# A change to a kernel

A Trainium2 kernel in raw Bass. Each change is traced through the code before it is run; then its result is given, and at the end why.

## The inputs

From the reference program:

~~~python
kernel_name = 'mk_audio_tower_d1_tok_audfeat768_r4_e9f6dd'
~~~

The reference program's inputs, by name, type and shape:

~~~text
x: float32 [8, 1024, 192]
L0_tok_w: float32 [192, 1]
L0_tok_b: float32 [1]
L0_attn_Wq: float32 [4, 192, 192]
L0_attn_bq: float32 [4, 192]
L0_attn_Wk: float32 [4, 192, 192]
L0_attn_bk: float32 [4, 192]
L0_attn_Wv: float32 [4, 192, 192]
L0_attn_bv: float32 [4, 192]
L0_attn_Wc: float32 [4, 192, 192]
L0_attn_bc: float32 [4, 192]
L0_attn_Wo: float32 [4, 192, 192]
L0_attn_bo: float32 [4, 192]
L0_attn_g1: float32 [4, 192]
L0_attn_b1: float32 [4, 192]
L0_attn_Wi: float32 [4, 192, 768]
L0_attn_bi: float32 [4, 768]
L0_attn_Wo2: float32 [4, 768, 192]
L0_attn_bo2: float32 [4, 192]
L0_attn_g2: float32 [4, 192]
L0_attn_b2: float32 [4, 192]
L0_ffn_enc_w: float32 [192, 64]
L0_ffn_enc_b: float32 [64]
L0_ffn_sw_w: float32 [64, 8]
L0_ffn_sw_b: float32 [8]
L0_ffn_w1: float32 [8, 192, 64]
L0_ffn_b1: float32 [8, 64]
L0_ffn_w2: float32 [8, 64, 192]
L0_ffn_b2: float32 [8, 192]
~~~

## The kernel

This version passes the check below. Parts that the changes do not touch are left out, as marked.

~~~python
import itertools
import math
from contextlib import ExitStack
import concourse.bass as bass
from concourse import mybir
ALU = mybir.AluOpType
ACT = mybir.ActivationFunctionType
F32 = mybir.dt.float32
F32R = mybir.dt.float32r
I32 = mybir.dt.int32
AX = mybir.AxisListType
B, N, D = 8, 1024, 192
KEEP = int(round(N * 0.7))
L, H, DH = 4, 12, 16
F = 768
R, E = 64, 8
LN_EPS, BLOCK_EPS = 1e-5, 1e-12
T = 6
P = 120
S = T * P
HALF = S // 2
# ... lines 22 to 24 left out
XT = N // 128
COS, DOT = 0, 1
GROUPS, GH = 3, 4
SPANS = GROUPS * 2
STEPS = L * B
SLOTS = STEPS + B
PARTS = 2
Q_PARTS = (0, 0, 1)
K_PARTS = (0, 1, 0)
KQ = len(Q_PARTS) * DH
ROWS = KQ + PARTS
PAIRS, LANE = H // 2, 64
DIAGONAL = 1.0 - math.exp(-1.0)
MAX_TILES = H * T * 2
LAST = (KEEP - 1) // T
FULL = KEEP - LAST * T
# ... lines 41 to 43 left out
class Tally:
    def __init__(self, sem, before=0):
        self.sem, self.before, self.count = sem, before, 0
    def add(self, instruction, by=1):
        instruction.then_inc(self.sem, by)
        self.count += by
        return self.before + self.count
    def now(self):
        return self.before + self.count
class Ring:
    def __init__(self, depth, before=0, bank=0):
        self.depth, self.before, self.bank, self.count = depth, before, bank, 0
    def take(self):
        k = self.count
        self.count += 1
        return (self.bank + k) % self.depth, self.before + k + 1
# ... lines 60 to 70 left out
def sort_tokens(nc, x, tok_w, tok_b, scores_d, sorted_d, state_d):
    with ExitStack() as ctx:
        sb = lambda name, shape, dt=F32: ctx.enter_context(nc.sbuf_tensor("so_" + name, shape, dt))
        sem = lambda name: ctx.enter_context(nc.semaphore("so_" + name))
# ... lines 75 to 82 left out
        before = sb("before", [128, 128])
# ... lines 84 to 88 left out
        kept_x = sb("kept", [P, B, T * D])
# ... lines 90 to 106 left out
        kept_loaded = sem("kept_loaded")
# ... lines 108 to 117 left out
        def _(sp):
# ... lines 119 to 126 left out
            sp.dma_start(score_row[:], scores_d.rearrange("a b -> (a b)").partition_broadcast(128)).then_inc(row_loaded, 16)
            def store(b):
                sp.wait_ge(normed, T * (b + 1))
                sp.dma_start(state_d[STEPS + b].rearrange("(p t) d -> p (t d)", t=T), kept_x[:, b, :]).then_inc(stored, 16)
# ... lines 131 to 138 stand in the diff
            for b in range(B - 3, B):
                store(b)
            sp.wait_ge(stored, 16 * B)
        @block.gpsimd
        def _(pool_e):
# ... lines 144 to 147 left out
            for b in range(B):
                nc.gpsimd.memset(first_row[:, b * XT:(b + 1) * XT], float(b * N)).then_inc(consts, 1)
# ... lines 150 to 159 left out
            for b in range(B):
                pool_e.wait_ge(ranked, b + 1)
                for t in range(XT):
                    k = b * XT + t
                    nc.gpsimd.indirect_dma_start(
                        out=sorted_d, out_offset=bass.IndirectOffsetOnAxis(ap=place[:, k:k + 1], axis=0),
# ... lines 166 to 176 left out
        def _(dve):
            nc.vector.memset(counts[:], 0.0).then_inc(vec, 1)
            for i in range(2):
                tiles = slice(i * B * XT // 2, (i + 1) * B * XT // 2)
                dve.wait_ge(x_loaded[i], 16 * (B // 2 + (2 if i == 0 else 0)))
                nc.vector.tensor_tensor(prod[:, tiles, :], x_all[:, tiles, :],
                                        w_bc[:, None, :].broadcast_to([128, B * XT // 2, D]), ALU.mult).then_inc(vec, 1)
                dve.wait_ge(vec, 2 * i + 2)
                nc.vector.tensor_reduce(score[:, tiles], prod[:, tiles, :], AX.X, ALU.add).then_inc(vec, 1)
# ... lines 186 to 192 left out
            def rank_batch(b, before_ops):
                done = Tally(vec, before_ops)
                row = b * N
                def spare():
                    if done.count >= JUNKS:
                        dve.wait_ge(vec, done.now() - JUNKS + 1)
                    return junk[:, done.count % JUNKS, :]
                for t in range(XT):
# ... lines 201 to 204 left out
                    done.add(nc.vector.tensor_scalar(spare()[:, 0:N - 128 * t],
                                                     score_row[:, bass.ds(row + 128 * t, N - 128 * t)], s, 0.0,
# ... lines 207 to 211 left out
                done.add(nc.vector.tensor_reduce(rank[:], counts[:], AX.X, ALU.add))
                dve.wait_ge(vec, done.now())
                nc.vector.tensor_tensor(place[:, bass.ds(b * XT, XT)], rank[:], first_row[:, bass.ds(b * XT, XT)],
                                        ALU.add).then_inc(ranked, 1)
                dve.wait_ge(ranked, b + 1)
# ... lines 217 to 223 stand in the diff
                combine_stats(nc, dve, done, stats, mean_var, mean_gap, D).then_inc(moments, 1)
                dve.wait_ge(moments, b + 1)
                assert done.count == NORM_OPS
            def norm_rows(b):
# ... lines 228 to 232 left out
            def rows_of(b, t):
                return kept_x[:, bass.ds(b, 1), t * D:(t + 1) * D].rearrange("p a d -> p (a d)")
# ... lines 235 to 243 left out
                row_moments(b, B * RANK_OPS + b * NORM_OPS + START)
                norm_rows(b)
KINDS_SLOTS = SPANS * T
STEP_TILES = 2 * KINDS_SLOTS
# ... lines 248 to 256 stand in the diff
PROJ_TILES = ((0, 1), (2,))
HIDDEN_AT = {22: 0, 24: 1, 26: 2, 28: 3, 32: 4, 34: 5}
GELU_AT = KINDS_SLOTS + 1
MLP_OUT_AT = {40: 0, 42: 1, 46: 2, 48: 3, 52: 4, 58: 5}
X_TURNED_AT, C_TURNED_AT = 0, 56
QUERY_AT = {2: 0, 4: 1}
KEY_AT = {14: 0, 16: 1}
# ... lines 264 to 274 stand in the diff
    names = [("x", n, c) for c in range(DC) if at == X_TURNED_AT]
    names += [("q", n, 2 * QUERY_AT[at] + half) for half in range(2) if at in QUERY_AT]
    names += [("k", n, 2 * KEY_AT[at] + half) for half in range(2) if at in KEY_AT]
# ... lines 278 to 282 left out
    names += [("mid", n, c) for c in range(DC) if at == MID_TURNED_AT]
    names += [("hid", n, 2 * HIDDEN_AT[at] + half) for half in range(2) if at in HIDDEN_AT]
    return names + [("mlp", n, MLP_OUT_AT[at]) for _ in range(at in MLP_OUT_AT)]
# ... lines 286 to 298 stand in the diff
                if at % T == 2 and n * STEP_SPANS + at // T:
                    yield "out", n * STEP_SPANS + at // T - 1
                if n:
                    yield from tail_names(n - 1, at)
                if n + 1 < STEPS:
                    yield from projection_names(n + 1, at)
    yield "out", STEPS * STEP_SPANS - 1
    for at in range(STEP_TILES):
        yield from tail_names(STEPS - 1, at)
BANKS = 3
JOB = {name: i for i, name in enumerate(job_names())}
N_PROJ, N_MLP, N_NORM = 2 * 4 + 4, 2 * 4 + 6, 2
N_STACK = 2 * 2 * len(Q_PARTS)
N_MAX = 2 * PARTS
START_OPS = 5
def layers(nc, w, parts_d, state_d):
    with ExitStack() as ctx:
        sb = lambda name, shape, dt=F32: ctx.enter_context(nc.sbuf_tensor("la_" + name, shape, dt))
        sem = lambda name: ctx.enter_context(nc.semaphore("la_" + name))
        q_stack = sb("q_stack", [LANE + ROWS, PAIRS, S], F32R)
        k_stack = sb("k_stack", [LANE + ROWS, PAIRS, S], F32R)
        c_stack = sb("c_stack", [LANE + KQ, PAIRS, S], F32R)
        d_stack = sb("d_stack", [LANE + KQ, PAIRS, S], F32R)
        prob = sb("prob", [P, 3, GH, HALF])
        resid = sb("resid", [P, T, D])
        x1 = sb("x1", [P, T, D])
        xT = sb("xT", [2 * LANE, DC, HALF])
        featT = sb("featT", [2 * LANE, DC, HALF])
        ctxt, mid = (sb(n, [P, T // 2, DC, 2 * LANE]) for n in ("ctx", "mid"))
        partial = sb("partial", [P, 3, GH * DH])
        hid = sb("hid", [128, FM, S])
# ... lines 330 to 332 left out
        o_sb = sb("o_sb", [128, HALF])
        opT = sb("opT", [128, MT * S])
        part = [sb(f"part{i}", [DM, MT, S], F32R) for i in range(PARTS)]
# ... lines 336 to 346 left out
        neg_max = sb("neg_max", [P, GROUPS, 2, T * GH])
# ... lines 348 to 356 left out
        score_ps = ctx.enter_context(nc.psum_tensor("la_score", [128, GH, 512], F32))
        out_ps = ctx.enter_context(nc.psum_tensor("la_out", [128, 512], F32))
        job_ps = ctx.enter_context(nc.psum_tensor("la_job", [128, BANKS, 512], F32))
        x_in = c_tok[:, :, :].rearrange("p t d -> p (t d)").rearrange("p (t c f) -> p t c f", c=DC, f=2 * LANE)
# ... lines 361 to 368 left out
        qk_loaded = [sem(f"qk_loaded{g}") for g in range(GROUPS)]
        c_loaded = [sem(f"c_loaded{g}") for g in range(GROUPS)]
        m_loaded = [sem(f"m_loaded{g}") for g in range(GROUPS)]
        parts_stored = sem("parts_stored")
        x_stored = sem("x_stored")
        scores_ready = sem("scores_ready")
        exp_done = sem("exp_done")
        pv_done = sem("pv_done")
        o_copied = sem("o_copied")
        bank_full = sem("bank_full")
        bank_free = [sem(f"bank_free{i}") for i in range(BANKS)]
# ... lines 380 to 393 left out
        ctx_ready = sem("ctx_ready")
        c_taken = sem("c_taken")
        squared = sem("squared")
        summed = sem("summed")
        c_unit = sem("c_unit")
        gelu_done = sem("gelu_done")
        pool = sem("pool")
        block = ctx.enter_context(nc.Block())
        def slot_of_input(n):
            return STEPS + n if n < B else n - B
        def layer_of(n):
            return n // B
        def bank_of(name):
            return JOB[name] % BANKS
        def full(engine, *name):
            engine.wait_ge(bank_full, JOB[name] + 1)
            return bank_of(name)
        def freed(engine, *name):
            engine.wait_ge(bank_free[bank_of(name)], JOB[name] // BANKS + 1)
        @block.sync
        def _(sp):
            def load_input(n):
                rows = state_d[slot_of_input(n)].rearrange("(p l t) (c d) -> l p (t c) d", l=2, t=T // 2, d=LANE)
                for half in range(2):
                    sp.dma_start(x_in.rearrange("p t c f -> p (t c) f")[:, :, half * LANE:(half + 1) * LANE], rows[half]
                                 ).then_inc(x_loaded, 16)
            def load_projection(y):
                for dst, src in (
                        *((tile[lane:lane + LANE], w[name][y].rearrange("(k p) n -> p k n", p=LANE))
                          for tile, name in ((wq, "Wq"), (wk, "Wk"), (wcv[:, :, 0:D], "Wc"), (wcv[:, :, D:2 * D], "Wv"))
                          for lane in (0, LANE)),
# ... lines 425 to 432 left out
            def load_mlp(y):
                for dst, src in (
                        (bo[:], w["bo"][y].partition_broadcast(P)),
                        *((tile[lane:lane + LANE], w[name][y].rearrange("(k p) n -> p k n", p=LANE))
                          for tile, name in ((wo, "Wo"), (wi, "Wi")) for lane in (0, LANE)),
# ... lines 438 to 447 left out
            def store_result(n):
                sp.wait_ge(x_out, n + 1)
                sp.dma_start(state_d[n].rearrange("(p t) d -> p t d", t=T), x1[:]).then_inc(x_stored, 16)
            def store_parts(operand, count):
                sp.wait_ge(low_ready, count)
# ... lines 453 to 455 left out
            def load_stack(stack, operand, order, g, loaded):
                pairs = slice(g * GH // 2, (g + 1) * GH // 2)
                for i, p in enumerate(order):
                    for lane in range(2):
                        first = lane * LANE + i * DH
# ... lines 461 to 469 left out
            def load_max(n, g):
                for half in range(2):
                    freed(sp, "turn", n, g, half)
                for i in range(PARTS):
                    for lane in range(2):
                        row = lane * LANE + KQ + i
                        sp.dma_start(q_stack[row:row + 1, g * GH // 2:(g + 1) * GH // 2, :].bitcast(F32),
                                     maxT[i][lane * GH // 2:(lane + 1) * GH // 2, :].bitcast(F32)
                                     ).then_inc(m_loaded[g], 16)
            load_input(0)
# ... lines 480 to 489 left out
            for g in range(GROUPS):
                load_c(g)
            for i in range(4):
                freed(sp, "c", 0, i)
            load_input(1)
            for n in range(STEPS):
                sp.wait_ge(scores_ready, n * STEP_UNITS + 1)
                load_qk(2)
                load_max(n, 0)
                if n + 1 < STEPS:
                    for g in range(GROUPS):
                        sp.wait_ge(qk_loaded[g], 16 * N_STACK * (n + 1))
# ... lines 502 to 504 left out
                if (n + 2) % B == 0 and n + 2 < STEPS:
                    for t in range(T):
                        freed(sp, "cv", n + 1, t)
                    load_projection(layer_of(n + 2))
                if n + 1 < STEPS:
                    sp.wait_ge(parts_stored, 16 * PARTS * (3 * n + 5))
                    sp.wait_ge(scores_ready, n * STEP_UNITS + STEP_UNITS // 2 + 2 * 2 * T)
                    load_qk(0)
                load_max(n, 2)
# ... lines 514 to 531 stand in the diff
                load_residual(n)
                if n and n % B == 0:
                    load_mlp(layer_of(n))
                if n:
# ... lines 536 to 539 left out
            sp.wait_ge(x_stored, 16 * STEPS)
        @block.tensor
        def _(pe):
            def mm(out, a, b, start=True, stop=True):
                return nc.tensor.matmul(out, a, b, start=start, stop=stop)
            done = Tally(bank_full)
            def take(*name):
                i = JOB[name]
                assert i >= done.count
                if i >= BANKS:
                    pe.wait_ge(bank_free[i % BANKS], i // BANKS)
                return i % BANKS
            def turn_features(name, n, src):
                for c in range(DC):
                    bank = take(name, n, c)
# ... lines 555 to 557 left out
            def turn_operand(n, src):
                for i in range(4):
                    m, half = divmod(i, 2)
                    bank = take("c", n, i)
# ... lines 562 to 565 left out
            def both_lanes(names, product, parts=1):
                banks = [take(*name) for name in names]
# ... lines 568 to 576 left out
            def project_t(name, n, weights, m):
                both_lanes([(name, n, 2 * m + half) for half in range(2)], lambda i, c, half, lane, bank: mm(
                    job_ps[0:DM, bank, 0:HALF], weights[lane, c, m * DM:(m + 1) * DM], xT[lane, c, :], c == 0, c == DC - 1))
            def scores(n, at, pair):
                kind, rest = divmod(at, KINDS_SLOTS)
                gh, kt = divmod(rest, T)
                g, half = divmod(gh, 2)
                unit = n * STEP_UNITS + 2 * at + pair
                if unit >= 2:
                    pe.wait_ge(exp_done, unit - 1)
                if pair == 0 and at % (2 * T) == 0:
                    if kind == COS:
                        pe.wait_ge(c_loaded[g], 16 * N_STACK * (n + 1))
                    else:
                        pe.wait_ge(m_loaded[g], 16 * N_MAX * (n + 1))
                ks, qs, rows = (d_stack, c_stack, KQ) if kind == COS else (k_stack, q_stack, ROWS)
                for j in (2 * pair, 2 * pair + 1):
                    lane, h = j % 2 * LANE, (g * GH + j) // 2
                    last = mm(score_ps[0:P, j, 0:HALF], ks[lane:lane + rows, h, kt * P:(kt + 1) * P],
                              qs[lane:lane + rows, h, half * HALF:(half + 1) * HALF])
                last.then_inc(scores_ready, 1)
            def values(n, at):
                gh, kt = at % KINDS_SLOTS // T, at % T
                g = gh // 2
                pe.wait_ge(exp_done, n * STEP_UNITS + 2 * at + 2)
                span = n * STEP_SPANS + at // T
                if kt == 0 and span:
                    pe.wait_ge(o_copied, span)
                if at < KINDS_SLOTS and at % (2 * T) == 0:
                    pe.wait_ge(v_ready, GROUPS * n + g + 1)
                rows = kept(kt)
                for j in range(GH):
                    last = mm(out_ps[32 * j:32 * j + 32, 0:HALF], v_aug[0:rows, kt, g * GH + j, :],
                              prob[0:rows, kt % 3, j, :], kt == 0, kt == T - 1)
                last.then_inc(pv_done, 1)
            def turn_out(span):
                bank = take("out", span)
                pe.wait_ge(o_copied, span + 1)
                for t in range(3):
                    last = nc.tensor.transpose(job_ps[0:P, bank, t * 128:(t + 1) * 128], o_sb[:, t * P:(t + 1) * P], ident[:])
                done.add(last)
# ... lines 618 to 632 stand in the diff
                    bank = take("turn", n, g, half)
                    for t in range(3):
                        tile = half * 3 + t
                        last = nc.tensor.transpose(job_ps[0:T * H, bank, t * P:(t + 1) * P],
# ... lines 637 to 639 left out
            def output_projection(n, i):
                tiles = PROJ_TILES[i]
                both_lanes([("proj", n, i, half) for half in range(2)], lambda i, c, half, lane, bank: mm(
                    job_ps[0:P, bank, i * D:(i + 1) * D], featT[lane, c, tiles[i] * P:(tiles[i] + 1) * P], wo[lane, c, :],
                    c == 0, c == DC - 1), len(tiles))
            def mlp_in(n, m):
                both_lanes([("hid", n, 2 * m + half) for half in range(2)], lambda i, c, half, lane, bank: mm(
                    job_ps[:, bank, 0:HALF], wi[lane, c, m * 128:(m + 1) * 128], featT[lane, c, :], c == 0, c == DC - 1))
            def mlp_out(n, t):
                if t == 0:
                    pe.wait_ge(gelu_done, n + 1)
                bank = take("mlp", n, t)
                for k in range(FM):
                    last = mm(job_ps[0:P, bank, 0:D], hid[:, k, t * P:(t + 1) * P], wo2[:, k, :], k == 0, k == FM - 1)
                done.add(last)
            def tail_jobs(n, at):
# ... lines 656 to 658 left out
                if at in PROJ_AT:
                    if PROJ_AT[at] == 0:
                        pe.wait_ge(mlp_loaded, 16 * N_MLP * (layer_of(n) + 1))
                        for c in range(DC):
                            freed(pe, "ctx", n, c)
# ... lines 664 to 667 left out
                if at in HIDDEN_AT:
                    if HIDDEN_AT[at] == 0:
                        for c in range(DC):
                            freed(pe, "mid", n, c)
# ... lines 672 to 674 left out
            def projection_jobs(n, at):
# ... lines 676 to 678 left out
                if at in QUERY_AT:
                    if QUERY_AT[at] == 0:
                        pe.wait_ge(proj_loaded, 16 * N_PROJ * (layer_of(n) + 1))
                        for c in range(DC):
                            freed(pe, "x", n, c)
# ... lines 684 to 687 left out
                    project_cv(n, t)
                if at == C_TURNED_AT:
                    pe.wait_ge(c_unit, n + 1)
                    turn_operand(n, c_tok)
# ... lines 692 to 698 stand in the diff
                    scores(n, first, 0)
                    maxima(n, first)
                    scores(n, first, 1)
                    if n or first:
# ... lines 703 to 710 stand in the diff
                        if at % T == 2 and n * STEP_SPANS + at // T:
                            turn_out(n * STEP_SPANS + at // T - 1)
                        if n:
# ... lines 714 to 719 stand in the diff
            for at in range(STEP_TILES):
                tail_jobs(STEPS - 1, at)
            assert done.count == len(JOB)
        @block.scalar
        def _(act):
            def copy_turned(name, n, dst, scale=1.0, bias=0.0):
                for c in range(0, DC, 2):
                    bank = full(act, name, n, c)
                    nc.scalar.activation(dst[:, c, :], job_ps[:, bank, 0:HALF], ACT.Identity,
                                         scale=scale if isinstance(scale, float) else scale[:, c:c + 1],
                                         bias=bias if isinstance(bias, float) else bias[:, c:c + 1]
                                         ).then_inc(bank_free[bank], 1)
            def take_operand(name, n, m, bias):
                bank = full(act, name, n, 2 * m + 1)
                nc.scalar.activation(opT_view[:, m, HALF:S], job_ps[0:DM, bank, 0:HALF], ACT.Identity,
                                     bias=bias[:, m:m + 1]).then_inc(bank_free[bank], 1)
            def take_hidden(n, m):
                bank = full(act, "hid", n, 2 * m + 1)
                nc.scalar.activation(hid[:, m, HALF:S], job_ps[:, bank, 0:HALF], ACT.Identity,
                                     bias=bi_col[:, m:m + 1]).then_inc(bank_free[bank], 1)
            def gelu(n):
                for i in range(2 * FM):
                    freed(act, "hid", n, i)
                nc.scalar.activation(hid[:], hid[:], ACT.Gelu).then_inc(gelu_done, 1)
            def copy_out(span):
                act.wait_ge(pv_done, T * (span + 1))
                if span:
                    full(act, "out", span - 1)
                nc.scalar.activation(o_sb[:], out_ps[:, 0:HALF], ACT.Identity).then_inc(o_copied, 1)
# ... lines 749 to 755 left out
            def projection(n, at):
# ... lines 757 to 759 left out
                    if QUERY_AT[at] == 0 and n:
                        act.wait_ge(low_ready, 3 * n)
                    take_operand("q", n, QUERY_AT[at], bq_col)
                if at in KEY_AT:
# ... lines 764 to 791 stand in the diff
                    gelu(STEPS - 1)
                tail(STEPS - 1, at)
        @block.vector
        def _(dve):
            def copy_operand(n):
                for i in range(4):
                    m, half = divmod(i, 2)
                    bank = full(dve, "c", n, i)
                    nc.vector.tensor_copy(opT_view[:, m, half * HALF:(half + 1) * HALF], job_ps[0:DM, bank, 0:HALF]
                                          ).then_inc(bank_free[bank], 1)
            def take_cv(n, t):
                bank = full(dve, "cv", n, t)
                nc.vector.tensor_tensor(c_tok[:, t, :], job_ps[0:P, bank, 0:D], bcv[:, 0:D], ALU.add).then_inc(c_taken, 1)
                nc.vector.tensor_tensor(v_next[:, t, :], job_ps[0:P, bank, D:2 * D], bcv[:, D:2 * D],
                                        ALU.add).then_inc(bank_free[bank], 1)
            def sum_squares(n):
                dve.wait_ge(squared, n + 1)
                nc.vector.tensor_reduce(c_norm[:], squares_view.rearrange("p (h d) -> p h d", d=DH), AX.X,
                                        ALU.add).then_inc(summed, 1)
            def copy_turned(name, n, dst):
                bank = full(dve, name, n, 1)
                if name == "mid":
                    nc.vector.tensor_scalar(dst[:, 1, :], job_ps[:, bank, 0:HALF], g1_col[:, 1:2], b1_col[:, 1:2],
                                            ALU.mult, ALU.add).then_inc(bank_free[bank], 1)
                else:
                    nc.vector.tensor_copy(dst[:, 1, :], job_ps[:, bank, 0:HALF]).then_inc(bank_free[bank], 1)
            def take_operand(name, n, m, bias):
                bank = full(dve, name, n, 2 * m)
                nc.vector.tensor_scalar(opT_view[:, m, 0:HALF], job_ps[0:DM, bank, 0:HALF], bias[:, m:m + 1], None, ALU.add
                                        ).then_inc(bank_free[bank], 1)
            def take_hidden(n, m):
                bank = full(dve, "hid", n, 2 * m)
                nc.vector.tensor_scalar(hid[:, m, 0:HALF], job_ps[:, bank, 0:HALF], bi_col[:, m:m + 1], None, ALU.add
                                        ).then_inc(bank_free[bank], 1)
            def split_high(name, n, count):
                for i in range(4):
                    freed(dve, name, n, i)
                if count > 1:
                    dve.wait_ge(parts_stored, 16 * PARTS * (count - 1))
                nc.vector.tensor_copy(part[0][:, :, :], opT_view).then_inc(high_ready, 1)
            def take_out(span):
                kind, gh = divmod(span % STEP_SPANS, SPANS)
                g, half = divmod(gh, 2)
                bank = full(dve, "out", span)
                if kind == COS:
                    nc.vector.scalar_tensor_tensor(
                        out=fixed[:, :, :, :].rearrange("p t j c -> p t (j c)"),
                        in0=v_aug[:, half * 3:half * 3 + 3, g * GH:(g + 1) * GH, :].rearrange("p t j c -> p t (j c)"),
                        scalar=DIAGONAL, in1=job_ps[0:P, bank, 0:3 * 128].rearrange("p (t c) -> p t c", t=3),
                        op0=ALU.mult, op1=ALU.add).then_inc(bank_free[bank], 1)
                else:
                    nc.vector.tensor_copy(fixed[:, :, :, :].rearrange("p t j c -> p t (j c)"),
                                          job_ps[0:P, bank, 0:3 * 128].rearrange("p (t c) -> p t c", t=3)
                                          ).then_inc(bank_free[bank], 1)
            def invert_out(span):
                freed(dve, "out", span)
                nc.vector.reciprocal(recip[:], fixed[:, :, :, DH]).then_inc(inverted, 1)
            def out_rows(gh):
                g, half = divmod(gh, 2)
                return ctxt[:, :, g, half * LANE:(half + 1) * LANE]
            def add_out(span):
                kind, gh = divmod(span % STEP_SPANS, SPANS)
                out = out_rows(gh) if kind == COS else partial[:, :, :]
                dve.wait_ge(inverted, span + 1)
                nc.vector.tensor_tensor(out.rearrange("p t (j d) -> p t j d", d=DH), fixed[:, :, :, 0:DH],
                                        recip[:, :, :, None].broadcast_to([P, 3, GH, DH]), ALU.mult).then_inc(scaled, 1)
# ... lines 858 to 860 left out
            def take_rows(rows, bank):
                nc.vector.tensor_tensor(x1[:, rows, :],
                                        job_ps[0:P, bank, 0:(rows.stop - rows.start) * D].rearrange("p (t d) -> p t d", d=D),
                                        resid[:, rows, :], ALU.add).then_inc(bank_free[bank], 1)
            def row_stats(rows, stats_ready, *name):
                freed(dve, *name)
                for t in range(rows.start, rows.stop):
                    nc.vector.bn_stats(stats[:, t, :], x1[:, t, :]).then_inc(stats_ready, 1)
# ... lines 869 to 887 stand in the diff
                    dve.wait_ge(m_loaded[g - 1], 16 * N_MAX * (n + (g > 0)))
                for half in range(2):
                    bank = full(dve, "turn", n, g, half)
                    cols = slice(half * HALF, (half + 1) * HALF)
                    done.add(nc.vector.tensor_copy(maxT[0][:, cols], job_ps[0:GH, bank, 0:HALF]))
                    dve.wait_ge(vec, done.now())
                    nc.vector.tensor_tensor(maxT[1][:, cols], job_ps[0:GH, bank, 0:HALF],
                                            maxT[0][:, cols].bitcast(F32), ALU.subtract).then_inc(bank_free[bank], 1)
# ... lines 896 to 898 left out
            done.add(nc.vector.memset(v_aug[:, :, :, DH:DH + 1], 2.0))
            for lane in (0, LANE):
                done.add(nc.vector.memset(k_stack[lane + KQ - DH:lane + ROWS, :, :].bitcast(F32), 1.0))
# ... lines 902 to 904 left out
            def tail(n, at):
                if at == CTX_TURNED_AT:
                    copy_turned("ctx", n, featT)
                if at in PROJ_AT:
                    if PROJ_AT[at] == 0:
                        dve.wait_ge(resid_in, n + 1)
                        if n:
                            dve.wait_ge(x_stored, 16 * n)
                    tiles = PROJ_TILES[PROJ_AT[at]]
                    halves = [slice(tiles[0] + 3 * half, tiles[-1] + 3 * half + 1) for half in range(2)]
                    for half in range(2):
                        take_rows(halves[half], full(dve, "proj", n, PROJ_AT[at], half))
# ... lines 917 to 922 left out
                if at in MLP_OUT_AT:
# ... lines 924 to 926 left out
                    take_rows(slice(t, t + 1), full(dve, "mlp", n, t))
                    row_stats(slice(t, t + 1), stats2, "mlp", n, t)
            def projection(n, at):
# ... lines 930 to 943 left out
                if at in CV_AT and n:
                    dve.wait_ge(v_ready, GROUPS * n)
# ... lines 946 to 951 left out
                    dve.wait_ge(summed, n + 1)
                    copy_operand(n)
                if at == C_SPLIT_AT:
# ... lines 955 to 969 stand in the diff
                            join_max(n, MAX_JOINED_AT[at])
                        if at in MAX_TURNED_AT:
                            take_turned_max(n, MAX_TURNED_AT[at])
                        if at % T == 2 and n * STEP_SPANS + at // T:
                            take_out(n * STEP_SPANS + at // T - 1)
# ... lines 975 to 978 left out
            take_out(STEP_SPANS * STEPS - 1)
            invert_out(STEP_SPANS * STEPS - 1)
            add_out(STEP_SPANS * STEPS - 1)
            for at in range(STEP_TILES):
                tail(STEPS - 1, at)
        @block.gpsimd
        def _(gp):
# ... lines 986 to 1011 left out
            def place_v(n, g):
                for t in range(T):
                    freed(gp, "cv", n, t)
                if n:
                    gp.wait_ge(pv_done, (n - 1) * STEP_TILES + KINDS_SLOTS + (g + 1) * 2 * T)
# ... lines 1017 to 1034 left out
            def split_low(count):
                gp.wait_ge(high_ready, count)
# ... lines 1037 to 1096 left out
def experts(nc, w, sorted_d, state_d, out):
    with ExitStack() as ctx:
        sb = lambda name, shape, dt=F32: ctx.enter_context(nc.sbuf_tensor("ex_" + name, shape, dt))
        sem = lambda name: ctx.enter_context(nc.semaphore("ex_" + name))
# ... lines 1101 to 1117 left out
        prob = sb("prob", [P, T, E])
        prob_max = sb("prob_max", [P, T])
        first = sb("first", [P, E])
# ... lines 1121 to 1131 left out
        job_ps = ctx.enter_context(nc.psum_tensor("ex_job", [128, EX_BANKS, 512], F32))
# ... lines 1133 to 1137 left out
        bank_free = sem("bank_free")
# ... lines 1139 to 1143 left out
        exp_done = sem("exp_done")
# ... lines 1145 to 1149 left out
        def rows(b):
# ... lines 1151 to 1154 left out
        def _(sp):
# ... lines 1156 to 1173 left out
            with sp.Fori(0, B) as b:
                sp.wait_ge(added, b + 1)
                sp.wait_ge(bank_free, EX_JOBS * b + EX_BANKS)
                load((b + 1) % B, rows(b + 1))
                sp.wait_ge(bank_free, EX_JOBS * (b + 1) + EX_BANKS)
                sp.dma_start(out[bass.ds(b, 1), 0:LAST * T, :].rearrange("a (p t) d -> p (a t) d", t=T),
                             result[0:LAST, :, :]).then_inc(out_stored, 16)
# ... lines 1181 to 1184 left out
        def _(gp):
            nc.gpsimd.memset(ident[:], 0.0).then_inc(pool, 1)
            nc.gpsimd.memset(spread[:], 1.0).then_inc(pool, 1)
            for e in range(E):
                nc.gpsimd.memset(first[:, e:e + 1], float(E - e)).then_inc(consts, 1)
# ... lines 1190 to 1205 left out
        def _(pe):
            def mm(out_, a, b_, start=True, stop=True):
                return nc.tensor.matmul(out_, a, b_, start=start, stop=stop)
            def take(ring):
                bank, use = ring.take()
                pe.wait_ge(bank_free, use)
                return bank
            def copied(ring):
                pe.wait_ge(bank_free, ring.before + ring.count + EX_BANKS)
# ... lines 1215 to 1227 left out
            with pe.Fori(0, B) as b:
# ... lines 1229 to 1257 left out
                for c in range(EC):
                    for half in range(2):
                        bank = take(ring)
                        mm(job_ps[:, bank, 0:HALF], spread[:, c * 128:(c + 1) * 128],
                           onehotT[:, half * HALF:(half + 1) * HALF]).then_inc(bank_full, 1)
                copied(ring)
                for i in range(3):
                    bank = take(ring)
                    for t in (2 * i, 2 * i + 1):
                        to = job_ps[0:P, bank, (t % 2) * D:(t % 2 + 1) * D]
# ... lines 1268 to 1274 left out
        def _(act):
            with act.Fori(0, B) as b:
                act.wait_ge(logits_ready, b + 1)
                nc.scalar.activation(prob[:], logit[:], ACT.Exp).then_inc(exp_done, 1)
                for i in range(2):
                    act.wait_ge(bank_free, b * EX_JOBS + TURN_JOBS + 2 + 1 + (i + 1) * EC + EX_BANKS)
# ... lines 1281 to 1283 left out
        def _(dve):
            nc.vector.memset(total[:], 0.0).then_inc(bank_free, EX_BANKS)
            nc.vector.memset(top[:], 0.0).then_inc(out_stored, 1)
            dve.wait_ge(out_stored, 1)
            dve.wait_ge(bank_free, EX_BANKS)
            def link(instruction):
                dve.wait_ge(vec, done.add(instruction))
            def full(ring):
                bank, use = ring.take()
                dve.wait_ge(bank_full, use)
                return bank
            def by_expert(v):
                return v[:, :, None].broadcast_to([P, T, E])
            def add_rows(b, tiles):
                dve.wait_ge(x_loaded, 32 * (b + 1))
                nc.vector.tensor_tensor(h[:, tiles, :], h[:, tiles, :], attn[:], ALU.add).then_inc(added, 1)
# ... lines 1300 to 1313 left out
            def copy_turned(ring):
                for m in range(MT):
                    for half in range(2):
                        bank = full(ring)
                        nc.vector.tensor_copy(yT[:, m, half * HALF:(half + 1) * HALF],
                                              job_ps[0:DM, bank, 0:HALF]).then_inc(bank_free, 1)
# ... lines 1320 to 1329 left out
            with dve.Fori(0, B) as b:
                ring = Ring(EX_BANKS, b * EX_JOBS + TURN_JOBS, TURN_JOBS)
                done = Tally(vec, b * EX_VEC + EX_VEC_NORM)
                for half in range(2):
                    bank = full(ring)
                    nc.vector.tensor_scalar(encT[:, half * HALF:(half + 1) * HALF], job_ps[0:R, bank, 0:HALF],
                                            enc_b[:, 0:1], None, ALU.add).then_inc(bank_free, 1)
                bank = full(ring)
                nc.vector.tensor_tensor(logit[:], job_ps[0:P, bank, 0:T * E].rearrange("p (t e) -> p t e", e=E),
                                        sw_b[:, None, :].broadcast_to([P, T, E]), ALU.add).then_inc(bank_free, 1)
                dve.wait_ge(bank_free, ring.before + ring.count + EX_BANKS)
                link(nc.vector.tensor_reduce(top[:], logit[:], AX.X, ALU.max))
                nc.vector.tensor_tensor(logit[:], logit[:], by_expert(top), ALU.subtract).then_inc(logits_ready, 1)
                for i in range(2 * EC):
                    c, half = divmod(i, 2)
                    bank = full(ring)
                    nc.vector.tensor_scalar(hid[:, c, half * HALF:(half + 1) * HALF], job_ps[:, bank, 0:HALF],
                                            b1[:, c:c + 1], None, ALU.add).then_inc(bank_free, 1)
                    if i == 1:
                        dve.wait_ge(exp_done, b + 1)
# ... lines 1350 to 1359 left out
                for half in range(2):
                    bank = full(ring)
                    nc.vector.tensor_copy(onehotT[:, half * HALF:(half + 1) * HALF],
                                          job_ps[0:E, bank, 0:HALF]).then_inc(bank_free, 1)
                for c in range(EC):
                    if c % (EC // 2) == 0:
                        dve.wait_ge(gelu_done, 2 * b + 1 + c // (EC // 2))
                    for half in range(2):
                        bank = full(ring)
                        part = hid[:, c, half * HALF:(half + 1) * HALF]
                        nc.vector.tensor_tensor(part, part, job_ps[:, bank, 0:HALF], ALU.mult).then_inc(bank_free, 1)
                add_rows(b + 1, rows(b + 1))
                dve.wait_ge(out_stored, 32 * b + 1)
                for i in range(3):
                    bank = full(ring)
                    for t in (2 * i, 2 * i + 1):
# ... lines 1376 to 1379 left out
                        if t % 2:
                            summed.then_inc(bank_free, 1)
# ... lines 1382 to 1389 left out
                dve.wait_ge(bank_free, ring.before + ring.count + EX_BANKS)
                assert ring.count == EX_JOBS and done.count == EX_VEC, done.count
def audio_tower(nc, w, out):
    scores_d = nc.dram_tensor("scores_scratch", (B * XT, 128), F32, kind="Internal").ap()
    sorted_d = nc.dram_tensor("sorted_scratch", (B * N, D), F32, kind="Internal").ap()
    state_d = nc.dram_tensor("state_scratch", (SLOTS, S, D), F32, kind="Internal").ap()
# ... lines 1396 to 1425 left out
~~~

## The check

Each version is built for the chip and then run in the instruction-level simulator with its race detector on. The run must end, and the outputs must be finite and agree with the reference within bounds. A version can fail by a data race, a semaphore race, a deadlock, NaN or inf, wrong values, a read of memory that it has not written, or a refusal by the build. The simulator fills memory that was never written with NaN and refuses most reads of bytes that still belong to an earlier tile.

## Change 1, to the kernel above

~~~diff
--- before.py
+++ after.py
@@ -131,8 +131,14 @@
             for b in range(B):
                 sp.wait_ge(scattered[b], 16 * XT)
                 if b:
-                    sp.wait_ge(kept_loaded, 16 * b)
-                sp.dma_start(kept_x[:, b, :], sorted_d[b * N:b * N + S].rearrange("(p t) d -> p (t d)", t=T)
+                    sp.wait_ge(kept_loaded, 48 * b)
+                for rows, first, count in ((slice(0, LAST), 0, LAST * T), (slice(LAST, P), LAST * T, FULL)):
+                    tiles = T if count > T else FULL
+                    sp.dma_start(kept_x[rows, b, 0:tiles * D],
+                                 sorted_d[b * N + first:b * N + first + count].rearrange("(p t) d -> p (t d)", t=tiles)
+                                 ).then_inc(kept_loaded, 16)
+                sp.dma_start(kept_x[LAST:P, b, FULL * D:T * D],
+                             sorted_d[b * N + KEEP - (T - FULL):b * N + KEEP].rearrange("(p t) d -> p (t d)", t=T - FULL)
                              ).then_inc(kept_loaded, 16)
                 if b >= 3:
                     store(b - 3)
@@ -217,7 +223,7 @@
                 assert done.count == RANK_OPS
             def row_moments(b, before_ops):
                 done = Tally(vec, before_ops)
-                dve.wait_ge(kept_loaded, 16 * (b + 1))
+                dve.wait_ge(kept_loaded, 48 * (b + 1))
                 for t in range(T):
                     done.add(nc.vector.bn_stats(stats[:, t, :], rows_of(b, t)))
                 dve.wait_ge(vec, done.now())
@@ -248,9 +254,10 @@
 STEP_UNITS = 2 * STEP_TILES
 STEP_SPANS = 2 * SPANS
 DC = D // LANE
-MAX_FROM = 53
-GROUP_SLOTS = STEP_TILES // GROUPS
-MAX_JOINED_AT = {4: 0, 28: 1, 52: 2}
+MANY = 4 * P
+MAX_FROM = 54
+GROUP_MAXIMA = STEP_TILES // 2 // GROUPS
+MAX_JOINED_AT = {5: 0, 29: 1, 53: 2}
 MAX_TURNED_AT = {8: 0, 30: 1, 54: 2}
 CTX_TURNED_AT, MID_TURNED_AT = 6, 20
 PROJ_AT = {10: 0, 12: 1}
@@ -264,11 +271,10 @@
 CV_AT = {GELU_AT: range(T // 2)}
 Q_SPLIT_AT, K_SPLIT_AT, C_SPLIT_AT = 5, 17, 58
 SQUARES_AT = 43
-def max_slot(at):
-    return (at - MAX_FROM) % STEP_TILES
-def max_tile(slot):
-    rest = slot % GROUP_SLOTS
-    return 2 * (slot // GROUP_SLOTS) + rest // (2 * T), rest // 2 % T, rest % 2
+def max_index(at):
+    return (at - MAX_FROM) % STEP_TILES // 2
+def max_tile(index):
+    return index // T, index % T
 def max_step(n, at):
     return n + (at >= MAX_FROM)
 def projection_names(n, at):
@@ -286,13 +292,12 @@
 def job_names():
     for at in range(STEP_TILES):
         yield from projection_names(0, at)
-    for at in range(MAX_FROM, STEP_TILES):
-        yield from (("max", 0, max_slot(at), lane) for lane in range(2))
+    for at in range(MAX_FROM, STEP_TILES, 2):
+        yield from (("max", 0, max_index(at), i) for i in range(3))
     for n in range(STEPS):
         for first in range(0, STEP_TILES, 2):
-            for at in (first, first + 1):
-                if max_step(n, at) < STEPS:
-                    yield from (("max", max_step(n, at), max_slot(at), lane) for lane in range(2))
+            if max_step(n, first) < STEPS:
+                yield from (("max", max_step(n, first), max_index(first), i) for i in range(3))
             for at in (first, first + 1):
                 if at in MAX_TURNED_AT:
                     yield from (("turn", n, MAX_TURNED_AT[at], half) for half in range(2))
@@ -514,18 +519,19 @@
                 if n + 1 < STEPS:
                     sp.wait_ge(scores_ready, n * STEP_UNITS + STEP_UNITS // 2 + 4 * 2 * T)
                     load_qk(1)
+                if n + 2 < STEPS:
+                    for i in range(4):
+                        freed(sp, "c", n + 1, i)
+                    if n + 2 >= B:
+                        sp.wait_ge(x_stored, 16 * (n + 2 - B + 1))
+                    load_input(n + 2)
+                if n + 1 < STEPS:
                     for g in range(GROUPS):
                         sp.wait_ge(c_loaded[g], 16 * N_STACK * (n + 1))
                     store_parts(1, 3 * n + 6)
                     sp.wait_ge(parts_stored, 16 * PARTS * (3 * n + 6))
                     for g in range(GROUPS):
                         load_c(g)
-                if n + 2 < STEPS:
-                    for i in range(4):
-                        freed(sp, "c", n + 1, i)
-                    if n + 2 >= B:
-                        sp.wait_ge(x_stored, 16 * (n + 2 - B + 1))
-                    load_input(n + 2)
                 if n:
                     for t in range(T):
                         freed(sp, "mlp", n - 1, t)
@@ -618,15 +624,19 @@
             def maxima(n, at):
                 if max_step(n, at) == STEPS:
                     return
-                slot = max_slot(at)
-                pair, qt, half = max_tile(slot)
-                if slot % GROUP_SLOTS == 0:
-                    pe.wait_ge(qk_loaded[slot // GROUP_SLOTS], 16 * N_STACK * (max_step(n, at) + 1))
-                for i in range(2):
-                    bank = take("max", max_step(n, at), slot, i)
-                    lane = i * LANE
-                    done.add(mm(job_ps[0:P, bank, 0:HALF], q_stack[lane:lane + KQ, pair, qt * P:(qt + 1) * P],
-                                k_stack[lane:lane + KQ, pair, half * HALF:(half + 1) * HALF]))
+                index = max_index(at)
+                pair, qt = max_tile(index)
+                if index % GROUP_MAXIMA == 0:
+                    pe.wait_ge(qk_loaded[index // GROUP_MAXIMA], 16 * N_STACK * (max_step(n, at) + 1))
+                second, first, both = (take("max", max_step(n, at), index, i) for i in range(3))
+                def product(lane, bank, cols, keys):
+                    rows = slice(lane * LANE, lane * LANE + KQ)
+                    return mm(job_ps[0:P, bank, cols], q_stack[rows, pair, qt * P:(qt + 1) * P], k_stack[rows, pair, keys])
+                few = S - MANY
+                product(0, both, slice(0, few), slice(MANY, S))
+                done.add(product(1, second, slice(0, MANY), slice(0, MANY)))
+                done.add(product(0, first, slice(0, MANY), slice(0, MANY)))
+                done.add(product(1, both, slice(few, 2 * few), slice(MANY, S)))
             def turn_max(n, g):
                 pe.wait_ge(max_ready, GROUPS * n + g + 1)
                 for half in range(2):
@@ -692,7 +702,7 @@
             pe.wait_ge(consts, 1)
             for at in range(STEP_TILES):
                 projection_jobs(0, at)
-            for at in range(MAX_FROM, STEP_TILES):
+            for at in range(MAX_FROM, STEP_TILES, 2):
                 maxima(-1, at)
             for n in range(STEPS):
                 for first in range(0, STEP_TILES, 2):
@@ -703,8 +713,6 @@
                         values(*divmod(n * STEP_TILES + first - 2, STEP_TILES))
                         values(*divmod(n * STEP_TILES + first - 1, STEP_TILES))
                     scores(n, first + 1, 0)
-                    maxima(n, first + 1)
-                    scores(n, first + 1, 1)
                     for at in (first, first + 1):
                         if at in MAX_TURNED_AT:
                             turn_max(n, MAX_TURNED_AT[at])
@@ -714,6 +722,7 @@
                             tail_jobs(n - 1, at)
                         if n + 1 < STEPS:
                             projection_jobs(n + 1, at)
+                    scores(n, first + 1, 1)
             for at in (STEP_TILES - 2, STEP_TILES - 1):
                 values(STEPS - 1, at)
             turn_out(STEP_SPANS * STEPS - 1)
@@ -764,28 +773,31 @@
                     if KEY_AT[at] == 0:
                         act.wait_ge(low_ready, 3 * n + 1)
                     take_operand("k", n, KEY_AT[at], bk_col)
+            def exponential(n, at, pair):
+                tile = n * STEP_TILES + at
+                act.wait_ge(scores_ready, 2 * tile + pair + 1)
+                if pair == 0 and tile >= 3:
+                    act.wait_ge(pv_done, tile - 2)
+                nc.scalar.activation(prob[:, at % 3, 2 * pair:2 * pair + 2, :],
+                                     score_ps[0:P, 2 * pair:2 * pair + 2, 0:HALF], ACT.Exp,
+                                     scale=-1.0 if at < KINDS_SLOTS else DH ** -0.5).then_inc(exp_done, 1)
             for at in range(STEP_TILES):
                 projection(0, at)
             for n in range(STEPS):
                 for first in range(0, STEP_TILES, 2):
+                    exponential(n, first, 0)
+                    exponential(n, first, 1)
+                    if first % T == 0 and (n or first):
+                        copy_out(n * STEP_SPANS + first // T - 1)
+                    exponential(n, first + 1, 0)
                     for at in (first, first + 1):
                         if at == GELU_AT and n:
                             gelu(n - 1)
-                        tile = n * STEP_TILES + at
-                        for pair in range(2):
-                            act.wait_ge(scores_ready, 2 * tile + pair + 1)
-                            if pair == 0 and tile >= 3:
-                                act.wait_ge(pv_done, tile - 2)
-                            nc.scalar.activation(prob[:, at % 3, 2 * pair:2 * pair + 2, :],
-                                                 score_ps[0:P, 2 * pair:2 * pair + 2, 0:HALF], ACT.Exp,
-                                                 scale=-1.0 if at < KINDS_SLOTS else DH ** -0.5).then_inc(exp_done, 1)
-                        if at == first and at % T == 0 and tile:
-                            copy_out(tile // T - 1)
-                    for at in (first, first + 1):
                         if n:
                             tail(n - 1, at)
                         if n + 1 < STEPS:
                             projection(n + 1, at)
+                    exponential(n, first + 1, 1)
             copy_out(STEPS * STEP_SPANS - 1)
             for at in range(STEP_TILES):
                 if at == GELU_AT:
@@ -869,19 +881,21 @@
             def take_maxima(n, at):
                 if max_step(n, at) == STEPS:
                     return
-                slot = max_slot(at)
-                pair, qt, half = max_tile(slot)
-                for lane in range(2):
-                    bank = full(dve, "max", max_step(n, at), slot, lane)
-                    g, col = pair // 2, qt * GH + lane * GH // 2 + pair % 2
-                    keys = job_ps[0:P, bank, 0:HALF].rearrange("p (t k) -> p t k", t=3)[:, :, 0:P if half == 0 else LAST]
-                    nc.vector.tensor_reduce(neg_max[:, g, half, col:col + 1], keys, AX.XY, ALU.max,
-                                            negate=True).then_inc(bank_free[bank], 1)
+                index = max_index(at)
+                pair, qt = max_tile(index)
+                g, cols = pair // 2, [qt * GH + lane * GH // 2 + pair % 2 for lane in range(2)]
+                for i, to in enumerate((neg_max[:, g, 0, cols[1]:cols[1] + 1], neg_max[:, g, 0, cols[0]:cols[0] + 1])):
+                    bank = full(dve, "max", max_step(n, at), index, i)
+                    nc.vector.tensor_reduce(to, job_ps[0:P, bank, 0:MANY], AX.X, ALU.max, negate=True
+                                            ).then_inc(bank_free[bank], 1)
+                bank = full(dve, "max", max_step(n, at), index, 2)
+                nc.vector.tensor_reduce(neg_max[:, g, 1, cols[0]:cols[1] + 1:GH // 2],
+                                        job_ps[0:P, bank, 0:2 * (S - MANY)].rearrange("p (h k) -> p h k", h=2), AX.X, ALU.max,
+                                        negate=True).then_inc(bank_free[bank], 1)
             def join_max(n, g):
                 view = lambda i: neg_max[:, g, i, :].rearrange("p (t h) -> p t h", h=GH)
-                for slot in range((g + 1) * GROUP_SLOTS - 2, (g + 1) * GROUP_SLOTS):
-                    for lane in range(2):
-                        freed(dve, "max", n, slot, lane)
+                for i in range(3):
+                    freed(dve, "max", n, (g + 1) * GROUP_MAXIMA - 1, i)
                 nc.vector.tensor_tensor(max_tok[:, g, 0:T, 0:GH], view(0), view(1), ALU.min).then_inc(max_ready, 1)
             def take_turned_max(n, g):
                 if g or n:
@@ -955,15 +969,13 @@
                     split_high("c", n, 3 * n + 3)
             for at in range(STEP_TILES):
                 projection(0, at)
-            for at in range(MAX_FROM, STEP_TILES):
+            for at in range(MAX_FROM, STEP_TILES, 2):
                 take_maxima(-1, at)
             for n in range(STEPS):
                 for first in range(0, STEP_TILES, 2):
                     take_maxima(n, first)
-                    if first % T == 4 and n * STEP_SPANS + first // T:
+                    if first % T == 4 and (n or first // T):
                         invert_out(n * STEP_SPANS + first // T - 1)
-                    take_maxima(n, first + 1)
-                    if first % T == 4 and n * STEP_SPANS + first // T:
                         add_out(n * STEP_SPANS + first // T - 1)
                     for at in (first, first + 1):
                         if at in MAX_JOINED_AT:
~~~

### Trace

1. Inventory, in diff order.
 - Sort, SP: one `kept_x` load per batch becomes three; the `kept_loaded` wait becomes `48 * b`.
 - `row_moments`: its wait becomes `48 * (b + 1)`.
 - Constants: `MANY`, `MAX_FROM = 54`, `GROUP_MAXIMA`, `MAX_JOINED_AT`; `max_index` and `max_tile` replace the slot functions.
 - `job_names`: three "max" jobs per even tile.
 - Layers, SP: `load_input(n + 2)` moves ahead of the c store and `load_c`.
 - PE: `maxima` has four products in three banks; `scores(n, first + 1, 1)` moves behind the tail and projection jobs.
 - ACT: `exponential` is split out, and its last call moves behind tail and projection. Gelu moves too.
 - DVE: `take_maxima`, `join_max` and the place of `add_out` change.

2. Sort shapes. KEEP = 717, S = 720, LAST = 716 // 6 = 119, FULL = 3.
 - Load one writes `kept_x[0:119, b, 0:1152]` from 714 rows at t=6, giving [119, 1152].
 - Load two has count 3, so tiles = 3. It writes `[119:120, b, 0:576]` from rows 714..716.
 - Load three writes `[119:120, b, 576:1152]` from the same three rows, 714..716.
 - All 120 partitions and 1152 columns are covered once. Each batch adds 48.

3. Can 48 be met by mixed increments? SP waits `kept_loaded >= 48 * b` before issuing batch b, so no increment of batch b+1 exists until batch b is complete. The value 48(b+1) therefore means everything has landed. For b=0 the target is 48, for b=7 it is 384. `store(b)` waits on `normed`, which follows the wait in `row_moments`. No race.

4. Do the copied rows change a result? Tokens 717..719 (partition 119, t=3..5) are now duplicates of tokens 714..716. Operand columns 479, 599 and 719 belong to them. `values` still cuts keys with `rows = kept(kt)`. The old reduction skipped these columns with `0:LAST`; the new one includes them. A duplicate key gives the same product as its original, so the maximum over 720 columns equals the maximum over 717. In the COS kind the diagonal term adds the row's own v, which is the same vector for the duplicate, so duplicates stay alike through the layers. Any small rounding gap only shifts the softmax stabiliser. The values hold.

5. Indices. STEP_TILES = 72 and GROUP_MAXIMA = 12. at=54 gives index 0, at=70 gives 8, at=0 of the next step gives 9, at=4 gives 11, at=6 gives 12, at=28 gives 23, at=30 gives 24 and at=52 gives 35. Group 0 ends at 4 and joins at 5; group 1 ends at 28 and joins at 29; group 2 ends at 52 and joins at 53. Turns stay at 8, 30 and 54, each in a later pair of tiles than its join. `max_tile(35)` = (5, 5). All 36 pair and query tiles are met once.

6. Job order against PE order. Names per `first` are three max, then turn, out, tail and projection. PE issues `maxima(n, first)` and then the same sequence. The three `take` calls come before any `done.add`, and the assertion asks only `i >= done.count`. With i0 = done.count the jobs are i0, i0+1, i0+2, so the banks are distinct. Increments follow on second (i0), first (i0+1) and the last product (i0+2). `product(0, both, ...)` has no increment but precedes the others, and the Trainium skill's TensorE page says matmuls complete in program order. DVE's waits match: i=0 goes to `cols[1]` (lane 1), i=1 to `cols[0]`, i=2 to both.

7. Question: do two row tiles collide in the `both` bank? Lane 0 reads partitions 0..47 and lane 1 reads 64..111. Both write job_ps[0:120, both], columns 0:240 and 240:480. The Trainium skill's PSUM page says two TensorE writes from different row tiles into one bank × quadrant at the same time collide, and queue order alone does not prevent it. The issue order is L0 both (240 columns), L1 second (480), L0 first (480), L1 both (240). L0 first uses the same array rows as L0 both, so it streams after it. Matmuls start in program order, so L1 both cannot start before L0 first starts. L1 both also follows L1 second on its own rows, 480 columns against the 240 of L0 both. The two writers of the bank are thus apart in time. This is a spacing argument, not a semaphore, so some risk remains.

8. PSUM sizes and bits. 480 fp32 is 1920 B of a 2048 B bank, and each moving operand has at most 480 columns. The second start=True on `both` clears written bits over the bank but not data, and nothing there accumulates, so columns 0:240 keep their values.

9. DVE operands. `cols[0]:cols[1] + 1:GH // 2` for qt=5, pair odd is 21:24:2, two elements within 24. The input [P, 2, 240] reduced over X gives [P, 2]. Each instruction has one PSUM tensor input and an SBUF output, which is legal. `join_max` waits on three consecutive jobs, which cover all three banks. Each bank's count is sequential through PE's `take`, so earlier partial maxima of the group are complete as well. Rewriting `neg_max` for group 0 begins at 54, long after join 5; the chain `max_ready`, turn, `full("turn")` orders it.

10. Does the moved `scores(first + 1, 1)` deadlock? Take n=1, first=10.
 - PE runs scores(10,0), maxima, scores(10,1), values 8 and 9, scores(11,0), the tail and projection jobs, then scores(11,1).
 - ACT runs exp(10,0), exp(10,1), exp(11,0), tail and projection, then exp(11,1). exp(11,0) needs `pv_done >= tile - 2`, which is values through tile 8, already issued.
 - PE's banks for the tail were last held by max jobs, which DVE frees in `take_maxima`, and the ctx copies that PE waits for come in the pair of tile 6.
 - scores(12,0) waits for exp(11,0) and scores(12,1) for exp(11,1). No cycle.
 - At first=0, n=1, `copy_out(11)` needs values through tile 71, which PE issues after scores(0,1). It stands after exp(0,1), so it is reachable. The last step calls `values` and `copy_out` after the loop as before.

11. Gelu at 37 now follows tail(36). Its hid jobs end at tile 34, and `mlp_out` first waits at 40. It closes.

12. q_stack and k_stack overwrites. `load_qk(0)` waits for scores through tile 47; group 0 maxima end at tile 4. `load_qk(1)` waits through tile 59; group 1 ends at 28. `load_qk(2)` waits for the next step's first score; group 2 ends at 52. PE at 54 waits on `qk_loaded[0]`, and SP issues that load before `load_max(n, 2)`, which needs turn 54. No circle arises.

13. SP move. `load_input(n + 2)` writes `c_tok` after all four c jobs of n+1 are freed; the transposes and the earlier squares and unit scaling precede them. For slot n-6 it waits for n-5 results, while n-1 stores were already issued in earlier iterations. The store of c's parts no longer precedes it, but that store works on `part`, not `c_tok`. Pool lines are partly left out, so a later Pool read of `c_tok` cannot be excluded from print; none shows.

14. `add_out` right after `invert_out` keeps `dve.wait_ge(inverted, span + 1)`, so the reciprocal is ordered.

15. Weighing: no certain fault is found. The riskiest access is the second row tile's write into `both`. `done.add(product(0, first, ...))`, standing between the two writers, keeps them apart. Left-out Pool lines are the lesser doubt. The forecast is that the version should pass; if it fails, a PSUM bank conflict is likeliest.

Verdict before the run: it passes the check (chance of passing: 77 in 100).

### Result

The version failed with a data race.

~~~text
PsumBankConflict: PSUM bank conflict (core 0): PE WRITE(la_job) and the earlier PE WRITE(la_job) both use PSUM bank 7, partitions 0-31, and nothing orders them: the earlier instruction is PE instruction #65 and engine PE is only synchronized with PE instructions through #64. PSUM collision: two Tensor Engine matmuls from different row tiles (stationary operands at SBUF partitions 0 and 64, tiling mode 64x128) write the same PSUM bank quadrant (partitions 0-119 and 0-119) without ordering. The PE array runs different row tiles of one tiling mode concurrently; on trn2 this is NRT error 1004 (PSUM_COLLISION) at 4 or more fp32 columns per matmul and silently wrong sums at 1-2 columns.
Prior Instruction I-5265 :  PE Matmult wait:S[la_bank_free2]>=7 out=[dt.float32@la_job_set+1024:[[1536, 120], [1, 240]]] in=[dt.float32r@la_k_stack_set+480:[[4320, 48], [1, 240]], dt.float32r@la_q_stack_set:[[4320, 48], [1, 120]]] start_tensor_calc=True stop_tensor_calc=True tile_size=(64, 128) tile_position=(0, 0) 
Current Instruction I-5268 :  PE Matmult out=[dt.float32@la_job_set+1264:[[1536, 120], [1, 240]]] in=[dt.float32r@la_k_stack_set+276960:[[4320, 48], [1, 240]], dt.float32r@la_q_stack_set+276480:[[4320, 48], [1, 120]]] start_tensor_calc=True stop_tensor_calc=True tile_size=(64, 128) tile_position=(64, 0)  update:S[la_bank_full]++1
~~~

## Trying a fix

Step 7 named this pair: I-5265 is the lane 0 `both` product, columns 0:240, and I-5268 the lane 1 one at +1264. Synchronisation through #64 stops short of #65. A repair must make PE wait for the lane 0 products, if both row tiles go on writing this bank; spacing is no order.

~~~diff
--- before.py
+++ after.py
@@ -637,4 +637,5 @@
                 done.add(product(1, second, slice(0, MANY), slice(0, MANY)))
                 done.add(product(0, first, slice(0, MANY), slice(0, MANY)))
+                pe.wait_ge(bank_full, done.now())
                 done.add(product(1, both, slice(few, 2 * few), slice(MANY, S)))
             def turn_max(n, g):
~~~

`done.now()` counts the increments of `second` and `first`, both issued before the wait, so PE cannot block on itself. Matmuls complete in order, hence the unsignalled lane 0 write to `both` is finished too. The counts of `bank_full` stay as they were. The failure came at PE instruction #65, so a later fault in the moved scores, exponentials or loads may still be hidden, the Pool lines being left out. Chance of passing: 84 in 100.

The patched version passed the check.

The run confirms that the wait on `bank_full` ends the conflict and that no second fault hid behind it in the check; the patched version was not run on a chip. The wait adds more order than needed. "A repair must make PE wait for the lane 0 products" is too wide: only the one that writes `both` needs it. A wait for the count of `second` alone would cover that write, since `second` is issued and completes after it; the patch also holds the last product until `first` is complete. The try's sentence "The failure came at PE instruction #65" misreads the message: #65 is the earlier write, the lane 0 one, and the conflict was raised at the later write, I-5268.

## Why change 1 failed

The deciding rule is in the message and in the Trainium skill's PSUM page: different row tiles may not access one bank × quadrant at the same time, and disjoint columns collide too. Before the change each lane's maximum took its own bank through `take("max", max_step(n, at), slot, i)`, so `maxima` had no such pair.

The pages forbid the unsynchronised pair on the chip. Whether these two streams would really overlap, with two 480-column products between them, is not run and stays unclear.

The trace in hindsight. Step 7 found the right pair and the right rule, that "queue order alone does not prevent it". It then closed the question with stream lengths: "The two writers of the bank are thus apart in time." The 480 columns of `second` against 240, and the order of starts, were taken as a substitute for a wait.

In the failing version `product(0, both, ...)` has no increment. Those on `second` and `first` go to `bank_full`, on which no printed PE line waits. PE's waits on `bank_free` in the three `take` calls all stand before the first product, so no wait stands between the two writes of `both`. That absence is what the race detector reports, whatever the spacing. The patched version adds such a wait and needs no new semaphore.

Step 15 repeated the error by saying that `done.add(product(0, first, ...))` keeps the writers apart. An instruction between two others is no completion wait. The in-order completion of step 6 supports the `bank_full` signal to DVE, and lets a PE wait on a later product's count cover the lane 0 write. Without a wait it does not license shared-bank writes across row tiles.

The index arithmetic of step 5 and the semaphore chain of step 10 hold.

To carry over. When a change packs matmuls of one tiling mode whose operands start at different row tiles into the same quadrant of one PSUM bank, look on PE between the two writes for an explicit drain or a semaphore wait for a count that shows the earlier write complete. Do not accept intervening matmuls or column counts as ordering.
